# A change to a kernel

A Trainium2 kernel in raw Bass. Each change is traced through the code before it is run; then its result is given, and at the end why.

## The inputs

From the reference program:

~~~python
kernel_name = 'mk_dlrm_tower_d1_rec_r8_d5a166'
~~~

The reference program's inputs, by name, type and shape:

~~~text
dense_ctx: float32 [512, 16]
ids: int32 [512, 40]
tbl_0: float32 [125000, 64]
tbl_1: float32 [1000, 64]
tbl_2: float32 [1000, 64]
tbl_3: float32 [1250, 64]
tbl_4: float32 [1000, 64]
tbl_5: float32 [125000, 64]
tbl_6: float32 [12500, 64]
tbl_7: float32 [12500, 64]
tbl_8: float32 [12500, 64]
tbl_9: float32 [125000, 64]
tbl_10: float32 [12500, 64]
tbl_11: float32 [1000, 64]
tbl_12: float32 [1000, 64]
tbl_13: float32 [12500, 64]
tbl_14: float32 [1250, 64]
tbl_15: float32 [1250, 64]
tbl_16: float32 [1000, 64]
tbl_17: float32 [1000, 64]
tbl_18: float32 [1000, 64]
tbl_19: float32 [1250, 64]
tbl_20: float32 [12500, 64]
tbl_21: float32 [1000, 64]
tbl_22: float32 [1250, 64]
tbl_23: float32 [1250, 64]
tbl_24: float32 [1250, 64]
tbl_25: float32 [1250, 64]
tbl_26: float32 [1250, 64]
tbl_27: float32 [12500, 64]
tbl_28: float32 [1000, 64]
tbl_29: float32 [1250, 64]
tbl_30: float32 [1000, 64]
tbl_31: float32 [1000, 64]
tbl_32: float32 [1000, 64]
tbl_33: float32 [1250, 64]
tbl_34: float32 [1250, 64]
tbl_35: float32 [1250, 64]
tbl_36: float32 [1250, 64]
tbl_37: float32 [1250, 64]
tbl_38: float32 [1250, 64]
tbl_39: float32 [1000, 64]
W_top1: float32 [796, 512]
b_top1: float32 [512]
W_top2: float32 [512, 256]
b_top2: float32 [256]
W_top3: float32 [256, 1]
L0_rec_W: float32 [780, 64, 64]
~~~

## The kernel

This version passes the check below. Lines that stand in the diff are not repeated here, as marked.

~~~python
from contextlib import ExitStack
import numpy as np
import concourse.bass as bass
from concourse import mybir
F32 = mybir.dt.float32
F32R = mybir.dt.float32r
I32 = mybir.dt.int32
ALU = mybir.AluOpType
ACT = mybir.ActivationFunctionType
P = 128
B, F, D = 512, 40, 64
BT = B // P
NPAIR = F // 2
ND = 16
N1, N2 = 512, 256
SEL_ROWS = 32
BANK_TILES = 64
CHUNK_STEPS = 8
SLOTS = 2 * CHUNK_STEPS
RAW, HL, STAT = 3, 2, 3
XB = 3
TR = 125
# ... lines 23 to 49 stand in the diff
    return bank, q, i // across
def z_groups():
    groups, n = [], 0
    while n < NT:
        w = 4 if n // BANK_TILES < NBANK - 1 else 3
        groups.append(list(range(n, n + w)))
        n += w
    return groups
GROUPS = z_groups()
def build(nc, dense_t, ids, ids_t, tables, w_pairs, w1_main, w1_last, w1_dense, b1, w2, b2, w3, out):
    with ExitStack() as ctx:
        def sb(name, shape, dt=F32):
            return ctx.enter_context(nc.sbuf_tensor(name, shape, dt))
        def ps(name, shape):
            return ctx.enter_context(nc.psum_tensor(name, shape, F32))
        def sem(name):
            return ctx.enter_context(nc.semaphore(name))
        idx = sb("idx", [P, BT, F], I32)
        rows = sb("rows", [P, F * BT * D])
        rows_v = rows[:, :].rearrange("p (k q c d) -> p k q c d", k=NPAIR, q=BT, c=2)
        V = sb("V", [P, NPAIR, B])
        VX = sb("VX", [P, 2, B])
        xs = sb("xs", [P, 2, 2, B], F32R)
        X = sb("X", [P, XB, 2, 2, B], F32R)
        wraw = sb("wraw", [P, RAW, SLOTS * D])
        wh = sb("wh", [P, HL, SLOTS * D], F32R)
# ... lines 76 to 93 stand in the diff
        RMAX = max(max(v) for v in PER.values())
        assert all(tables[2 * k + c].shape[0] == TR * PER[k][c] for k in PICKED for c in range(2))
        tab = rows[:, 0:2 * 2 * RMAX * D].rearrange("p (i c n) -> p i c n", i=2, c=2)
        idb = rows[:, 2 * 2 * RMAX * D:2 * 2 * RMAX * D + 4 * B].bitcast(I32).rearrange("p (i c b) -> p i c b", i=2, c=2)
        picked_under = -(-(4 * RMAX * D + 4 * B) // (2 * BT * D))
        one = zT[:, 0:2 * UNITS, :].rearrange("p (u c) b -> p u c b", c=2)
        row0 = sb("row0", [P, 2 * len(PICKED)])
        U = [ps(f"U{i}", [P, 2, B]) for i in range(UB)]
        zp = ps("zp", [P, B])
        T = ps("T", [P, B])
        ids_in = sem("ids_in")
        small_in = sem("small_in")
        w_mlp_in = sem("w_mlp_in")
        ident0, ident_ready = sem("ident0"), sem("ident_ready")
        sel0, sel_ready = sem("sel0"), sem("sel_ready")
        w1_zeroed = sem("w1_zeroed")
        rows_in = [sem(f"rows_in{k}") for k in range(NPAIR)]
        transposed = sem("transposed")
        v_saved, t_saved = sem("v_saved"), sem("t_saved")
        vx_in = sem("vx_in")
        x_low = sem("x_low")
        x_in = [sem(f"x_in{i}") for i in range(XB)]
        row0_ready = sem("row0_ready")
        table_in = [sem(f"table_in{i}") for i in range(2)]
        one_made, one_used = sem("one_made"), sem("one_used")
        raw_in = [sem(f"raw_in{i}") for i in range(RAW)]
        w_high, w_low = sem("w_high"), sem("w_low")
# ... lines 121 to 155 stand in the diff
        @block.gpsimd
        def _(pool):
            pool.memset(ident[:, :], 0.0).then_inc(ident0, 1)
            pool.wait_ge(ident0, 1)
            pool.affine_select(out=ident[:, :], in_=ident[:, :], compare_op=ALU.not_equal, fill=1.0, base=0,
                               pattern=[[-1, P]], channel_multiplier=1).then_inc(ident_ready, 1)
            for i, (k, c) in enumerate((k, c) for k in PICKED for c in range(2)):
                pool.iota(row0[0:TR, i:i + 1], [[0, 1]], base=0, channel_multiplier=PER[k][c],
                          allow_small_or_imprecise_dtypes=True).then_inc(row0_ready, 1)
            pool.wait_ge(ids_in, 16)
            for k in reversed(range(NPAIR)):
                if k in PICKED:
                    continue
                if k == picked_under - 1:
                    pool.wait_ge(one_used, n_units)
                for f in (2 * k, 2 * k + 1):
                    for q in range(BT):
# ... lines 173 to 180 stand in the diff
                i = PICKED.index(k)
                if i >= 2:
                    sp.wait_ge(one_used, units_before[PICKED[i - 1]])
                for c in range(2):
                    sp.dma_start(tab[0:TR, i % 2, c, 0:PER[k][c] * D],
                                 tables[2 * k + c].rearrange("(p r) d -> p (r d)", p=TR)).then_inc(table_in[i % 2], 16)
                sp.dma_start(idb[0:TR, i % 2], ids_t[2 * k:2 * k + 2, :].partition_broadcast(TR)
                             ).then_inc(table_in[i % 2], 16)
            load_tables(PICKED[0])
            sp.dma_start(idx[:, :, :], ids.rearrange("(q p) f -> p q f", p=P)).then_inc(ids_in, 16)
            def load_raw(j):
                if j >= RAW:
                    sp.wait_ge(w_low, j - RAW + 1)
                    sp.wait_ge(w_placed, 4 * (j - RAW + 1))
                sp.dma_start(wraw[:, j % RAW, :], w_pairs[j]).then_inc(raw_in[j % RAW], 16)
            def spread_pair(k):
                a = arrival(k)
                sp.wait_ge(t_saved, a + 1)
                sp.wait_ge(x_low, a + 1)
                if a >= XB:
                    sp.wait_ge(u_done, last_step_of[k + XB] + 1)
                for c in range(2):
                    for half in range(2):
                        sp.dma_start(X[half * D:(half + 1) * D, a % XB, c].bitcast(F32),
                                     xs[c * D:(c + 1) * D, a % 2].bitcast(F32)).then_inc(x_in[a % XB], 16)
# ... lines 206 to 212 stand in the diff
            for j in range(RAW):
                load_raw(j)
            load_tables(PICKED[1])
# ... lines 216 to 222 stand in the diff
                    if x == PICKED[1]:
                        load_tables(PICKED[2])
                    spread_pair(x)
                if what == "B" and x % 2:
                    place_pairs(x // 2)
# ... lines 228 to 238 stand in the diff
            sp.wait_ge(y_out, 16)
        @block.scalar
        def _(act):
            def split_high(j):
                act.wait_ge(raw_in[j % RAW], 16 * (j // RAW + 1))
# ... lines 244 to 260 stand in the diff
                nc.scalar.copy(V[:, k, :], T[:, :]).then_inc(v_saved, 1)
                if a >= 2:
                    act.wait_ge(x_in[(a - 2) % XB], 64 * ((a - 2) // XB + 1))
                nc.scalar.copy(xs[:, a % 2, 0, :], T[:, :]).then_inc(t_saved, 1)
# ... lines 265 to 287 stand in the diff
                save_z(saved)
                saved += 1
            act.wait_ge(small_in, 64)
            for n in range(N1 // P):
                act.wait_ge(h_done, n + 1)
                nc.scalar.activation(h1[:, n, :], U[n // 2][:, n % 2, :], ACT.Relu,
                                     bias=b1_sb[:, n:n + 1]).then_inc(h_saved, 1)
            for n in range(N2 // P):
                act.wait_ge(h_done, N1 // P + n + 1)
                nc.scalar.activation(h2[:, n, :], U[2][:, n, :], ACT.Relu,
                                     bias=b2_sb[:, n:n + 1]).then_inc(h_saved, 1)
            act.wait_ge(y_done, 1)
            nc.scalar.copy(y_sb[0:1, :], T[0:1, :]).then_inc(y_saved, 1)
        @block.vector
        def _(dve):
            def split_low(j):
                dve.wait_ge(w_high, j + 1)
                if j >= HL:
                    dve.wait_ge(w_placed, 4 * (j - HL + 1))
                nc.vector.tensor_tensor(wl[:, j % HL, :], wraw[:, j % RAW, :], wh[:, j % HL, :].bitcast(F32),
                                        ALU.subtract).then_inc(w_low, 1)
            def split_pair(k):
                a = arrival(k)
# ... lines 311 to 331 stand in the diff
                    last = nc.vector.tensor_tensor(p[:, 1, :], u[:, 1, :], VX[:, 0, :], ALU.mult)
                else:
                    m = names[0][1]
                    last = nc.vector.tensor_tensor(p[:, :, :], u[:, :, :],
                                                   V[:, m:m + 1, :].broadcast_to([P, 2, B]), ALU.mult)
                last.then_inc(mult_done, 1)
            nc.vector.memset(sel[:, :], 0.0).then_inc(sel0, 1)
            dve.wait_ge(sel0, 1)
            for q in range(2):
                nc.vector.memset(sel[q * D:(q + 1) * D, SEL_ROWS - 2 + q:SEL_ROWS - 1 + q], 1.0).then_inc(sel_ready, 1)
            def select(k):
                i = PICKED.index(k)
                dve.wait_ge(table_in[i % 2], 48 * (i // 2 + 1))
                if i == 0:
                    dve.wait_ge(row0_ready, 2 * len(PICKED))
                for t in range(max(PER[k])):
                    unit = units_before[k] + t
                    if unit >= UNITS:
                        dve.wait_ge(one_used, unit - UNITS + 1)
                    for c in range(2):
                        if t < PER[k][c]:
                            nc.vector.tensor_scalar(one[0:TR, unit % UNITS, c, :], idb[0:TR, i % 2, c, :],
                                                    row0[0:TR, 2 * i + c:2 * i + c + 1], float(t),
                                                    ALU.subtract, ALU.is_equal).then_inc(one_made, 1)
            waiting = []
            for what, x in order:
                if what == "T":
                    if x in PICKED:
                        select(x)
                    if x == PICKED[0]:
                        for j in range(2):
# ... lines 363 to 374 stand in the diff
        @block.tensor
        def _(pe):
            def transposes(k):
# ... lines 378 to 383 stand in the diff
                        pe.wait_ge(one_made, made_before[k] + sum(min(t + 1, r) for r in PER[k]))
                        for c in range(2):
                            if t < PER[k][c]:
                                last = nc.tensor.matmul(T[c * D:(c + 1) * D, :],
                                                        tab[0:TR, PICKED.index(k) % 2, c, t * D:(t + 1) * D],
                                                        one[0:TR, unit % UNITS, c, :],
                                                        start=t == 0, stop=t == PER[k][c] - 1)
                        last.then_inc(one_used, 1)
                        if t == max(PER[k]) - 1:
                            pe.wait_ge(one_used, unit + 1)
                            nc.tensor.nop().then_inc(transposed, 1)
                    return
                if a == 1:
                    pe.wait_ge(ident_ready, 1)
                pe.wait_ge(rows_in[k], 2 * BT * 16)
                for q in range(BT):
                    last = nc.tensor.transpose(T[:, q * P:(q + 1) * P],
# ... lines 401 to 425 stand in the diff
                    pe.wait_ge(z_saved, bank)
                for n in tiles:
                    _, q, r = z_place(n)
                    s, c = TILES[n]
                    of_quadrant = [m for m in range(bank * BANK_TILES, min(NT, (bank + 1) * BANK_TILES))
# ... lines 431 to 437 stand in the diff
            for what, x in order:
                if what == "T":
# ... lines 440 to 463 stand in the diff
                        pe.wait_ge(h_saved, b + 1)
                    last = nc.tensor.matmul(U[2][:, n, :], w2_sb[:, b, n * P:(n + 1) * P], h1[:, b, :],
                                            start=b == 0, stop=b == N1 // P - 1)
                last.then_inc(h_done, 1)
            pe.wait_ge(t_saved, NPAIR)
            for b in range(N2 // P):
                pe.wait_ge(h_saved, N1 // P + b + 1)
                last = nc.tensor.matmul(T[0:1, :], w3_sb[:, b:b + 1], h2[:, b, :], start=b == 0,
                                        stop=b == N2 // P - 1)
            last.then_inc(y_done, 1)
def laid_out(inputs):
    W = np.asarray(inputs["L0_rec_W"])
# ... lines 476 to 500 stand in the diff
        "ids": np.asarray(inputs["ids"]),
        "ids_t": np.asarray(inputs["ids"]).T,
        **{f"tbl_{f}": np.asarray(inputs[f"tbl_{f}"]) for f in range(F)},
        "w_pairs": w_pairs,
        "w1_main": W1[main].transpose(1, 0, 2),
        "w1_last": W1[last],
        "w1_dense": W1[F * (F - 1) // 2:],
        "b1": np.asarray(inputs["b_top1"]).reshape(N1 // P, P).T,
        "w2": W2.reshape(N1 // P, P, N2).transpose(1, 0, 2),
        "b2": np.asarray(inputs["b_top2"]).reshape(N2 // P, P).T,
        "w3": np.asarray(inputs["W_top3"]).reshape(N2 // P, P).T,
    }
def kernel(**inputs):
    import concourse.bacc as bacc
    from concourse.bass_utils import run_bass_kernel_spmd
    nc = bacc.Bacc("TRN2", target_bir_lowering=False, num_devices=1)
    arrays, aps = {}, {}
    for name, a in laid_out(inputs).items():
        a = np.ascontiguousarray(a)
        arrays[f"in_{name}"] = a
        aps[name] = nc.dram_tensor(f"in_{name}", a.shape, mybir.dt.from_np(a.dtype), kind="ExternalInput").ap()
    out = nc.dram_tensor("out_y", (B, 1), F32, kind="ExternalOutput").ap()
    tables = [aps.pop(f"tbl_{f}") for f in range(F)]
    build(nc, tables=tables, out=out, **aps)
    r = run_bass_kernel_spmd(nc, [arrays], core_ids=[0])
    return r.results[0]["out_y"]
~~~

## The check

Each version is built for the chip and then run in the instruction-level simulator with its race detector on. The run must end, and the outputs must be finite and agree with the reference within bounds. A version can fail by a data race, a semaphore race, a deadlock, NaN or inf, wrong values, a read of memory that it has not written, or a refusal by the build. The simulator fills memory that was never written with NaN and refuses most reads of bytes that still belong to an earlier tile.

## Change 1, to the kernel above

~~~diff
--- before.py
+++ after.py
@@ -23,27 +23,79 @@
 PICKED = [19, 17, 15]
 UNITS = 3
 UB, PB = 3, 4
+ROW_GROUPS = 8
+ROW_SETS = [(12, 14, 16, 18), (8, 9, 10, 11)]
+ROW_FIRST_BLOCK = 9
+ROW_SPACING = 4
+PLACE_AT_ONCE = 1
+ROW_SLACK = 1
+POOL_FROM, POOL_TAKES, POOL_EVERY = 66, 1, 2
+class Step:
+    def __init__(self, k, tiles):
+        self.k, self.tiles = k, tiles
+        self.group = self.i = self.w = self.pairs = None
+        self.on_pool = False
 def plan():
-    blocks = []
+    weights, groups, earliest = [], 0, 0
     for k in reversed(range(NPAIR)):
-        steps = []
-        for m in reversed(range(k + 1, NPAIR)):
-            if k % 2 == 0 and m == k + 1:
-                steps.append([(2 * k, (2 * m, 2 * m + 1), ("pair", m)), (2 * k + 1, (2 * k, 2 * m), ("even", k // 2))])
+        def pair_step(m):
+            return Step(k, [(2 * k + c, (2 * m, 2 * m + 1), ("pair", m)) for c in range(2)])
+        ms = [m for m in reversed(range(k + 1, NPAIR)) if k % 2 or m != k + 1]
+        sets = [s for s in ROW_SETS if k <= ROW_FIRST_BLOCK and s[0] > k]
+        while ms:
+            n = len(weights)
+            if sets and groups < ROW_GROUPS and n % CHUNK_STEPS <= ROW_SLACK and n >= earliest:
+                for i, m in enumerate(sets.pop(0)):
+                    ms.remove(m)
+                    weights.append(pair_step(m))
+                    weights[-1].group, weights[-1].i = groups, i
+                for st in weights[n:]:
+                    st.pairs = [s.tiles[0][2][1] for s in weights[n:]]
+                groups, earliest = groups + 1, n + 4 * ROW_SPACING - 1
             else:
-                steps.append([(2 * k + c, (2 * m, 2 * m + 1), ("pair", m)) for c in range(2)])
+                kept = [m for s in sets for m in s] if groups < ROW_GROUPS else []
+                m = next((m for m in ms if m not in kept), ms[0])
+                sets = [s for s in sets if m not in s]
+                ms.remove(m)
+                weights.append(pair_step(m))
         if k % 2:
-            steps.append([(2 * k + 1, (2 * k - 1, 2 * k), ("odd", k // 2))])
-        blocks.append((k, steps))
-    return blocks
-BLOCKS = plan()
-STEPS = [(k, n, st) for k, steps in BLOCKS for n, st in enumerate(steps)]
-TILES = [(s, c) for s, (_, _, st) in enumerate(STEPS) for c in range(len(st))]
-NS, NT = len(STEPS), len(TILES)
+            weights.append(Step(k, [(2 * k + 1, (2 * k - 1, 2 * k), ("odd", k // 2))]))
+        else:
+            m = k + 1
+            weights.append(Step(k, [(2 * k, (2 * m, 2 * m + 1), ("pair", m)),
+                                    (2 * k + 1, (2 * k, 2 * m), ("even", k // 2))]))
+    assert groups == ROW_GROUPS
+    steps, rows, since = [], [], ROW_SPACING
+    for w, st in enumerate(weights):
+        st.w = w
+        if st.group is not None:
+            rows.append(st)
+        else:
+            steps.append(st)
+            since += 1
+        if rows and since >= ROW_SPACING:
+            steps.append(rows.pop(0))
+            since = 1
+    steps += rows
+    n = 0
+    for s, st in enumerate(steps):
+        if st.group is None and s >= POOL_FROM and all(kind[0] == "pair" for _, _, kind in st.tiles):
+            st.on_pool = n % POOL_EVERY < POOL_TAKES
+            n += 1
+    return weights, steps
+WEIGHTS, STEPS = plan()
+NS = len(STEPS)
+TILES = [(s, c) for s, st in enumerate(STEPS) if st.group is None for c in range(len(st.tiles))]
+NT = len(TILES)
 NCHUNK = NS // CHUNK_STEPS
+NROWBANK = ROW_GROUPS * 16 // P
 NBANK = -(-NT // BANK_TILES)
+NZ = NBANK + NROWBANK
 LAST = NT - (NBANK - 1) * BANK_TILES
-assert NS % CHUNK_STEPS == 0 and NT * 2 == F * (F - 1) // 2 and LAST % 3 == 0
+assert NS % CHUNK_STEPS == 0 and ROW_GROUPS * 16 % P == 0 and LAST % 3 == 0
+assert NT * 2 + ROW_GROUPS * 16 == F * (F - 1) // 2
+def z_index(bank):
+    return bank if bank < NBANK - 1 else NZ - 1
 def z_place(n):
     bank, i = divmod(n, BANK_TILES)
     q, across = (i % 4, 4) if bank < NBANK - 1 else (i % 3, 3)
@@ -76,18 +128,19 @@
         wl = sb("wl", [P, HL, SLOTS * D], F32R)
         wst = sb("wst", [P, STAT, SLOTS, 2 * D], F32R)
         prod = sb("prod", [P, PB, 2, B])
-        zT = sb("zT", [P, NBANK, B])
+        row_prod = sb("row_prod", [P, 2, B])
+        zT = sb("zT", [P, NZ, B])
+        zb = zT[:, NBANK - 1:NBANK - 1 + NROWBANK].rearrange("p n (q z) -> p n q z", q=BT)
         ident = sb("ident", [P, P])
         sel = sb("sel", [P, 2 * SEL_ROWS - 2])
         b1_sb = sb("b1_sb", [P, N1 // P])
         b2_sb = sb("b2_sb", [P, N2 // P])
         w3_sb = sb("w3_sb", [P, N2 // P])
         y_sb = sb("y_sb", [1, B])
-        mlp_fields = (NBANK * N1 + N1 // P * N2) // (BT * D)
-        mlp = rows[:, (F - mlp_fields) * BT * D:]
-        w1_sb = mlp[:, 0:NBANK * N1].rearrange("p (k n) -> p k n", k=NBANK)
-        w2_sb = mlp[:, NBANK * N1:].rearrange("p (k n) -> p k n", k=N1 // P)
-        mlp_pair = (F - mlp_fields) // 2
+        w1_sb = rows[:, 0:NZ * N1].rearrange("p (k n) -> p k n", k=NZ)
+        w2_sb = wraw[:, NCHUNK % RAW, :].rearrange("p (k n) -> p k n", k=N1 // P)
+        assert NZ * N1 <= min(min(s) for s in ROW_SETS) * 2 * BT * D and N1 // P * N2 == SLOTS * D
+        pool_u = rows[:, :].rearrange("p (k n) -> p k n", k=NPAIR)[:, 13:NPAIR:2, :]
         h1 = prod[:, 0:2].rearrange("p a c b -> p (a c) b")
         h2 = prod[:, 2]
         PER = {k: [tables[2 * k + c].shape[0] // TR for c in range(2)] for k in PICKED}
@@ -121,35 +174,72 @@
         w_placed = sem("w_placed")
         u_done = sem("u_done")
         mult_done = sem("mult_done")
+        u_copied, pool_done = sem("u_copied"), sem("pool_done")
+        row_mult, row_summed = sem("row_mult"), sem("row_summed")
+        r_transposed, r_saved = sem("r_transposed"), sem("r_saved")
         z_done = sem("z_done")
         z_saved = sem("z_saved")
         h_done, h_saved = sem("h_done"), sem("h_saved")
         y_done, y_saved, y_out = sem("y_done"), sem("y_saved"), sem("y_out")
+        last_step_of = {st.k: s for s, st in enumerate(STEPS)}
+        first_step_of = {st.k: s for s, st in reversed(list(enumerate(STEPS)))}
+        sum_steps = [s for s, st in enumerate(STEPS) if st.group is None]
+        row_steps = [s for s, st in enumerate(STEPS) if st.group is not None]
+        pool_steps = [s for s, st in enumerate(STEPS) if st.on_pool]
+        dve_steps = [s for s in sum_steps if not STEPS[s].on_pool]
+        sum_number = {s: i for i, s in enumerate(sum_steps)}
+        row_number = {s: i for i, s in enumerate(row_steps)}
+        pool_number = {s: i for i, s in enumerate(pool_steps)}
+        dve_number = {s: i for i, s in enumerate(dve_steps)}
+        last_step_of_chunk = {}
+        for s, st in enumerate(STEPS):
+            j = st.w // CHUNK_STEPS
+            last_step_of_chunk[j] = max(s, last_step_of_chunk.get(j, 0))
+        place_after = {max(CHUNK_STEPS * (j - 2) + 2, last_step_of_chunk.get(j - STAT, -1) + 1): j
+                       for j in range(2, NCHUNK)}
+        R_AT = 8
         order = [("T", NPAIR - 1), ("T", NPAIR - 2)]
-        s = 0
-        for k, steps in BLOCKS:
-            order.append(("B", k))
-            if k >= 2:
-                order.append(("T", k - 2))
-            for _ in steps:
-                order.append(("U", s))
-                s += 1
+        for s, st in enumerate(STEPS):
+            if s == first_step_of[st.k]:
+                order.append(("B", st.k))
+                if st.k >= 2:
+                    order.append(("T", st.k - 2))
+            order.append(("U", s))
+            for bank in range(NROWBANK):
+                if s == min(NS - 1, row_steps[len(row_steps) // NROWBANK * (bank + 1) - 1] + R_AT):
+                    order.append(("R", bank))
         units_before, made_before, n_units, n_made = {}, {}, 0, 0
         for k in PICKED:
             units_before[k], made_before[k] = n_units, n_made
             n_units += max(PER[k])
             n_made += sum(PER[k])
-        last_step_of = {}
-        for s, (k, _, _) in enumerate(STEPS):
-            last_step_of[k] = s
-        first_step_of = {k: last_step_of[k] - len(steps) + 1 for k, steps in BLOCKS}
         step_of_tile = [s for s, _ in TILES]
-        first_tile = {}
+        last_tile = {}
         for n, (s, c) in enumerate(TILES):
-            first_tile.setdefault(s, n)
+            last_tile[s] = n
         group_of_tile = {n: g for g, tiles in enumerate(GROUPS) for n in tiles}
         last_group_of_bank = {n // BANK_TILES: g for g, tiles in enumerate(GROUPS) for n in tiles}
-        Z_LAG = 2
+        Z_LAG, POOL_LAG = 2, 5
+        def summed_by(x):
+            g, begun = 0, sum(s <= x for s in sum_steps)
+            def due(s):
+                if STEPS[s].on_pool:
+                    return s + POOL_LAG <= x or sum_number[s] + PB <= begun
+                return s + Z_LAG <= x
+            while g < len(GROUPS) and all(due(step_of_tile[n]) for n in GROUPS[g]):
+                g += 1
+            return g
+        def wait_u_read(engine, s):
+            if s in row_number:
+                engine.wait_ge(row_mult, 2 * (row_number[s] + 1))
+            elif s in pool_number:
+                engine.wait_ge(u_copied, pool_number[s] + 1)
+            else:
+                engine.wait_ge(mult_done, dve_number[s] + 1)
+        def wait_summed(engine, s):
+            n = sum_number[s] - PB
+            if n >= 0:
+                engine.wait_ge(z_done, group_of_tile[last_tile[sum_steps[n]]] + 1)
         def arrival(k):
             return NPAIR - 1 - k
         block = ctx.enter_context(nc.Block())
@@ -173,8 +263,14 @@
                         pool.indirect_dma_start(rows_v[:, k, q, f % 2, :], None, tables[f],
                                                 bass.IndirectOffsetOnAxis(ap=idx[:, q, f:f + 1], axis=0)
                                                 ).then_inc(rows_in[k], 16)
-            pool.wait_ge(transposed, arrival(mlp_pair) + 1)
-            pool.memset(w1_sb[0:96, NBANK - 1, :], 0.0).then_inc(w1_zeroed, 1)
+            pool.wait_ge(transposed, arrival(NZ - 1) + 1)
+            pool.memset(w1_sb[0:96, NZ - 1, :], 0.0).then_inc(w1_zeroed, 1)
+            for s in pool_steps:
+                i, m = pool_number[s], STEPS[s].tiles[0][2][1]
+                pool.wait_ge(u_copied, i + 1)
+                wait_summed(pool, s)
+                pool.tensor_tensor(prod[:, sum_number[s] % PB], pool_u[:, 2 * (i % 2):2 * (i % 2) + 2, :],
+                                   V[:, m:m + 1, :].broadcast_to([P, 2, B]), ALU.mult).then_inc(pool_done, 1)
         @block.sync
         def _(sp):
             def load_tables(k):
@@ -206,7 +302,8 @@
             def place_pairs(l):
                 sp.wait_ge(v_saved, arrival(2 * l) + 1)
                 if 2 * l + 2 < NPAIR:
-                    sp.wait_ge(mult_done, last_step_of[2 * l + 2] + 1)
+                    even = next(s for s in dve_steps if STEPS[s].tiles[-1][2] == ("even", l + 1))
+                    sp.wait_ge(mult_done, dve_number[even] + 1)
                 for i in range(2):
                     sp.dma_start(VX[0:D, i, :], V[i * D:(i + 1) * D, 2 * l, :]).then_inc(vx_in, 16)
                     sp.dma_start(VX[D:P, i, :], V[0:D, 2 * l + 1, :]).then_inc(vx_in, 16)
@@ -216,7 +313,7 @@
             sp.dma_start(b1_sb[:, :], b1).then_inc(small_in, 16)
             sp.dma_start(b2_sb[:, :], b2).then_inc(small_in, 16)
             sp.dma_start(w3_sb[:, :], w3).then_inc(small_in, 16)
-            sp.dma_start(zT[96:96 + ND, NBANK - 1, :], dense_t).then_inc(small_in, 16)
+            sp.dma_start(zT[96:96 + ND, NZ - 1, :], dense_t).then_inc(small_in, 16)
             load_raw(RAW)
             for what, x in order:
                 if what == "T":
@@ -228,11 +325,14 @@
                 if what == "U" and x % CHUNK_STEPS == 0 and x // CHUNK_STEPS + RAW + 1 < NCHUNK:
                     load_raw(x // CHUNK_STEPS + RAW + 1)
             sp.wait_ge(w1_zeroed, 1)
-            sp.dma_start(w1_sb[:, 0:NBANK - 1, :], w1_main).then_inc(w_mlp_in, 16)
+            sp.wait_ge(transposed, NPAIR)
+            sp.dma_start(w1_sb[:, 0:NZ - 1, :], w1_main).then_inc(w_mlp_in, 16)
             for q in range(3):
                 n = 2 * LAST // 3
-                sp.dma_start(w1_sb[32 * q:32 * q + n, NBANK - 1, :], w1_last[q]).then_inc(w_mlp_in, 16)
-            sp.dma_start(w1_sb[96:96 + ND, NBANK - 1, :], w1_dense).then_inc(w_mlp_in, 16)
+                sp.dma_start(w1_sb[32 * q:32 * q + n, NZ - 1, :], w1_last[q]).then_inc(w_mlp_in, 16)
+            sp.dma_start(w1_sb[96:96 + ND, NZ - 1, :], w1_dense).then_inc(w_mlp_in, 16)
+            sp.wait_ge(w_low, NCHUNK - RAW + 1)
+            sp.wait_ge(w_placed, 4 * (NCHUNK - RAW + 1))
             sp.dma_start(w2_sb, w2).then_inc(w_mlp_in, 16)
             sp.wait_ge(y_saved, 1)
             sp.dma_start(out.rearrange("b o -> o b"), y_sb[0:1, :]).then_inc(y_out, 16)
@@ -244,17 +344,22 @@
                 if j >= HL:
                     act.wait_ge(w_low, j - HL + 1)
                 nc.scalar.copy(wh[:, j % HL, :], wraw[:, j % RAW, :]).then_inc(w_high, 1)
-            def place(j, half, q, part):
+            def place(j, i):
+                q, high = i % 2, i < 2
+                if i == 0 and j >= STAT:
+                    act.wait_ge(u_done, last_step_of_chunk[j - STAT] + 1)
+                if i == 2:
+                    act.wait_ge(w_low, j + 1)
+                half = q if high else 1 - q
+                part = wraw[:, j % RAW, :] if high else wl[:, j % HL, :].bitcast(F32)
                 nc.scalar.copy(wst[half * D:(half + 1) * D, j % STAT, :, q * D:(q + 1) * D],
                                part[q * D:(q + 1) * D, :].rearrange("p (t e) -> p t e", e=D)).then_inc(w_placed, 1)
-            def place_weights(j):
-                if j >= STAT:
-                    act.wait_ge(u_done, CHUNK_STEPS * (j - STAT + 1))
-                for q in range(2):
-                    place(j, q, q, wraw[:, j % RAW, :])
-                act.wait_ge(w_low, j + 1)
-                for q in range(2):
-                    place(j, 1 - q, q, wl[:, j % HL, :].bitcast(F32))
+            def copy_u(s):
+                i = pool_number[s]
+                act.wait_ge(u_done, s + 1)
+                if i >= 2:
+                    act.wait_ge(pool_done, i - 1)
+                nc.scalar.copy(pool_u[:, 2 * (i % 2):2 * (i % 2) + 2, :], U[s % UB][:, :, :]).then_inc(u_copied, 1)
             def save_transposes(k):
                 a = arrival(k)
                 act.wait_ge(transposed, a + 1)
@@ -265,23 +370,30 @@
             def save_z(bank):
                 act.wait_ge(z_done, last_group_of_bank[bank] + 1)
                 n = P if bank < NBANK - 1 else 96
-                nc.scalar.copy(zT[0:n, bank, :], zp[0:n, :]).then_inc(z_saved, 1)
+                nc.scalar.copy(zT[0:n, z_index(bank), :], zp[0:n, :]).then_inc(z_saved, 1)
             for j in range(2):
                 split_high(j)
             for j in range(2):
-                place_weights(j)
-            g, saved = 0, 0
+                for i in range(4):
+                    place(j, i)
+            saved, placing = 0, []
             for what, x in order:
                 if what == "T":
                     save_transposes(x)
+                elif what == "R":
+                    act.wait_ge(r_transposed, x + 1)
+                    nc.scalar.copy(zT[:, NBANK - 1 + x, :], T[:, :]).then_inc(r_saved, 1)
                 elif what == "U":
+                    if x in pool_number:
+                        copy_u(x)
                     if x % CHUNK_STEPS == 0 and x // CHUNK_STEPS + 2 < NCHUNK:
                         split_high(x // CHUNK_STEPS + 2)
-                    if x % CHUNK_STEPS == 2 and x // CHUNK_STEPS + 2 < NCHUNK:
-                        place_weights(x // CHUNK_STEPS + 2)
-                    while g < len(GROUPS) and step_of_tile[GROUPS[g][-1]] <= x - Z_LAG:
-                        g += 1
-                    while saved < NBANK - 1 and last_group_of_bank[saved] < g:
+                    if x in place_after:
+                        placing += [(place_after[x], i) for i in range(4)]
+                    for _ in range(PLACE_AT_ONCE):
+                        if placing:
+                            place(*placing.pop(0))
+                    while saved < NBANK - 1 and last_group_of_bank[saved] < summed_by(x):
                         save_z(saved)
                         saved += 1
             while saved < NBANK:
@@ -311,21 +423,36 @@
                 dve.wait_ge(t_saved, a + 1)
                 nc.vector.tensor_tensor(xs[:, a % 2, 1, :], V[:, k, :], xs[:, a % 2, 0, :].bitcast(F32),
                                         ALU.subtract).then_inc(x_low, 1)
+            def multiply_rows(s):
+                st, i = STEPS[s], row_number[s]
+                m, dm = st.pairs[0], st.pairs[1] - st.pairs[0]
+                bank, at = divmod(16 * st.group + 8 * (st.i // 2), P)
+                dve.wait_ge(u_done, s + 1)
+                for q in range(2):
+                    if i:
+                        dve.wait_ge(row_summed, 2 * i - 1 + q)
+                    nc.vector.tensor_tensor(row_prod[:, q, :].rearrange("p (k n) -> p k n", k=4),
+                                            U[s % UB][:, q, :].rearrange("p (k n) -> p k n", k=4),
+                                            rows_v[:, m:m + 3 * dm + 1:dm, 2 * (st.i % 2) + q].rearrange(
+                                                "p k c d -> p k (c d)"), ALU.mult).then_inc(row_mult, 1)
+                for q in range(2):
+                    dve.wait_ge(row_mult, 2 * i + q + 1)
+                    nc.vector.tensor_reduce(zb[:, bank, 2 * (st.i % 2) + q, at:at + 8],
+                                            row_prod[:, q, :].rearrange("p (n e) -> p n e", e=D),
+                                            mybir.AxisListType.X, ALU.add).then_inc(row_summed, 1)
             def multiply(s):
-                k, n, st = STEPS[s]
-                names = [kind for _, _, kind in st]
+                st = STEPS[s]
+                names = [kind for _, _, kind in st.tiles]
                 dve.wait_ge(u_done, s + 1)
-                if s >= PB:
-                    old = s - PB
-                    dve.wait_ge(z_done, group_of_tile[first_tile[old] + len(STEPS[old][2]) - 1] + 1)
+                wait_summed(dve, s)
                 pairs = [m for name, m in names if name == "pair"]
                 if pairs:
                     dve.wait_ge(v_saved, arrival(min(pairs)) + 1)
                 for name, l in names:
                     if name != "pair":
                         dve.wait_ge(vx_in, 64 * (NPAIR // 2 - l))
-                p, u = prod[:, s % PB], U[s % UB]
-                if len(st) == 1:
+                p, u = prod[:, sum_number[s] % PB], U[s % UB]
+                if len(names) == 1:
                     last = nc.vector.tensor_tensor(p[:, 0, :], u[:, 0, :], VX[:, 1, :], ALU.mult)
                 elif names[1][0] == "even":
                     nc.vector.tensor_tensor(p[:, 0, :], u[:, 0, :], V[:, names[0][1], :], ALU.mult)
@@ -363,12 +490,15 @@
                             split_low(j)
                     waiting.append((x, 1))
                 elif what == "U":
-                    multiply(x)
+                    if x in row_number:
+                        multiply_rows(x)
+                    elif x in dve_number:
+                        multiply(x)
                     if x % CHUNK_STEPS == 0 and x // CHUNK_STEPS + 2 < NCHUNK:
                         split_low(x // CHUNK_STEPS + 2)
                     waiting = [(k, n - 1) for k, n in waiting]
                 due = [k for k, n in waiting if n < 0 or k >= NPAIR - 2
-                       or what == "U" and x == last_step_of[STEPS[x][0]]]
+                       or what == "U" and x == last_step_of[STEPS[x].k]]
                 for k in due:
                     split_pair(k)
                 waiting = [(k, n) for k, n in waiting if k not in due]
@@ -378,6 +508,8 @@
                 a = arrival(k)
                 if a:
                     pe.wait_ge(t_saved, a)
+                if r_before[k]:
+                    pe.wait_ge(r_saved, r_before[k])
                 if k in PICKED:
                     for t in range(max(PER[k])):
                         unit = units_before[k] + t
@@ -401,25 +533,54 @@
                                                rows_v[:, k, q, :, :].rearrange("p c d -> p (c d)"), ident[:, :])
                 last.then_inc(transposed, 1)
             def products(s):
-                k, n, st = STEPS[s]
-                a = arrival(k)
-                chunk = s // CHUNK_STEPS
-                if s % CHUNK_STEPS == 0:
-                    pe.wait_ge(w_placed, 4 * (chunk + 1))
-                if n == 0:
+                st = STEPS[s]
+                k, a, chunk = st.k, arrival(st.k), st.w // CHUNK_STEPS
+                pe.wait_ge(w_placed, 4 * (chunk + 1))
+                if s == first_step_of[k]:
                     pe.wait_ge(x_in[a % XB], 64 * (a // XB + 1))
                 if s >= UB:
-                    pe.wait_ge(mult_done, s - UB + 1)
-                for c, (centre, _, _) in enumerate(st):
-                    slot = 2 * (s % CHUNK_STEPS) + c
-                    for part in range(2):
-                        last = nc.tensor.matmul(U[s % UB][:, c, :], wst[:, chunk % STAT, slot, :],
-                                                X[:, a % XB, centre % 2, part, :], start=part == 0, stop=part == 1)
+                    wait_u_read(pe, s - UB)
+                if st.group is None:
+                    for c, (centre, _, _) in enumerate(st.tiles):
+                        slot = 2 * (st.w % CHUNK_STEPS) + c
+                        for part in range(2):
+                            last = nc.tensor.matmul(U[s % UB][:, c, :], wst[:, chunk % STAT, slot, :],
+                                                    X[:, a % XB, centre % 2, part, :], start=part == 0, stop=part == 1)
+                else:
+                    c = st.i // 2
+                    first = 2 * ((st.w - st.i) % CHUNK_STEPS) + c
+                    for i in range(2):
+                        q = 2 * (st.i % 2) + i
+                        for part in range(2):
+                            last = nc.tensor.matmul(U[s % UB][:, i, :], X[:, a % XB, c, part, q * P:(q + 1) * P],
+                                                    wst[:, chunk % STAT, first:first + 7:2, :],
+                                                    start=part == 0, stop=part == 1)
                 last.then_inc(u_done, 1)
+            def transpose_rows(bank):
+                pe.wait_ge(row_summed, 2 * len(row_steps) // NROWBANK * (bank + 1))
+                pe.wait_ge(t_saved, t_before[bank])
+                if bank:
+                    pe.wait_ge(r_saved, bank)
+                for q in range(BT):
+                    last = nc.tensor.transpose(T[:, q * P:(q + 1) * P], zb[:, bank, q, :], ident[:, :])
+                last.then_inc(r_transposed, 1)
+            t_before, r_before, n_t, n_r = {}, {}, 0, 0
+            for what, x in order:
+                if what == "T":
+                    r_before[x] = n_r
+                    n_t += 1
+                elif what == "R":
+                    t_before[x] = n_t
+                    n_r += 1
             def sums(g):
                 tiles = GROUPS[g]
                 bank = tiles[0] // BANK_TILES
-                pe.wait_ge(mult_done, step_of_tile[tiles[-1]] + 1)
+                of_dve = [dve_number[step_of_tile[n]] for n in tiles if step_of_tile[n] in dve_number]
+                of_pool = [pool_number[step_of_tile[n]] for n in tiles if step_of_tile[n] in pool_number]
+                if of_dve:
+                    pe.wait_ge(mult_done, max(of_dve) + 1)
+                if of_pool:
+                    pe.wait_ge(pool_done, max(of_pool) + 1)
                 if g == 0:
                     pe.wait_ge(sel_ready, 2)
                 if tiles[0] % BANK_TILES == 0 and bank:
@@ -431,7 +592,7 @@
                                    if z_place(m)[1] == q]
                     last = nc.tensor.matmul(zp[SEL_ROWS * q:SEL_ROWS * (q + 1), :],
                                             sel[:, SEL_ROWS - 2 - 2 * r:2 * SEL_ROWS - 2 - 2 * r],
-                                            prod[:, s % PB, c, :], start=n == of_quadrant[0],
+                                            prod[:, sum_number[s] % PB, c, :], start=n == of_quadrant[0],
                                             stop=n == of_quadrant[-1])
                 last.then_inc(z_done, 1)
             g = 0
@@ -440,24 +601,28 @@
                     transposes(x)
                 elif what == "U":
                     products(x)
-                    while g < len(GROUPS) and step_of_tile[GROUPS[g][-1]] <= x - Z_LAG:
+                    while g < summed_by(x):
                         sums(g)
                         g += 1
+                elif what == "R":
+                    transpose_rows(x)
             while g < len(GROUPS):
                 sums(g)
                 g += 1
             pe.wait_ge(w_mlp_in, 16 * 6)
             pe.wait_ge(small_in, 64)
             pe.wait_ge(z_saved, NBANK - 1)
-            pe.wait_ge(mult_done, NS)
+            pe.wait_ge(r_saved, NROWBANK)
+            for s in range(NS - UB, NS):
+                wait_u_read(pe, s)
             for n in range(N1 // P):
-                for b in range(NBANK - 1):
+                for b in range(NZ - 1):
                     nc.tensor.matmul(U[n // 2][:, n % 2, :], w1_sb[:, b, n * P:(n + 1) * P], zT[:, b, :],
                                      start=b == 0, stop=False)
             pe.wait_ge(z_saved, NBANK)
             for n in range(N1 // P):
-                nc.tensor.matmul(U[n // 2][:, n % 2, :], w1_sb[0:96 + ND, NBANK - 1, n * P:(n + 1) * P],
-                                 zT[0:96 + ND, NBANK - 1, :], start=False, stop=True).then_inc(h_done, 1)
+                nc.tensor.matmul(U[n // 2][:, n % 2, :], w1_sb[0:96 + ND, NZ - 1, n * P:(n + 1) * P],
+                                 zT[0:96 + ND, NZ - 1, :], start=False, stop=True).then_inc(h_done, 1)
             for n in range(N2 // P):
                 for b in range(N1 // P):
                     if n == 0:
@@ -476,25 +641,30 @@
     number = {pair: n for n, pair in enumerate(zip(*np.triu_indices(F, k=1)))}
     zeros = np.zeros((D, D), W.dtype)
     w = [[[zeros, zeros] for _ in range(SLOTS)] for _ in range(NCHUNK)]
-    order = []
-    for n, (s, c) in enumerate(TILES):
-        centre, partners, _ = STEPS[s][2][c]
-        for q, j in enumerate(partners):
-            p = number[(min(centre, j), max(centre, j))]
-            w[s // CHUNK_STEPS][2 * (s % CHUNK_STEPS) + c][q] = W[p] if centre < j else W[p].T
-            order.append(p)
+    product = {}
+    for st in WEIGHTS:
+        for c, (centre, partners, _) in enumerate(st.tiles):
+            for q, j in enumerate(partners):
+                p = number[(min(centre, j), max(centre, j))]
+                w[st.w // CHUNK_STEPS][2 * (st.w % CHUNK_STEPS) + c][q] = W[p] if centre < j else W[p].T
+                product[st.w, c, q] = p
     w_pairs = np.array(w).transpose(0, 2, 3, 1, 4).reshape(NCHUNK, P, SLOTS * D)
     W1 = np.asarray(inputs["W_top1"])
-    main = np.zeros((NBANK - 1, P), np.int64)
+    main = np.zeros((NZ - 1, P), np.int64)
     last = np.zeros((3, 2 * LAST // 3), np.int64)
-    for n in range(NT):
+    for n, (s, c) in enumerate(TILES):
         bank, q, r = z_place(n)
         for half in range(2):
-            p = order[2 * n + half]
             if bank < NBANK - 1:
-                main[bank, SEL_ROWS * q + 2 * r + half] = p
+                main[bank, SEL_ROWS * q + 2 * r + half] = product[STEPS[s].w, c, half]
             else:
-                last[q, 2 * r + half] = p
+                last[q, 2 * r + half] = product[STEPS[s].w, c, half]
+    for st in WEIGHTS:
+        if st.group is not None:
+            for c in range(2):
+                for half in range(2):
+                    bank, at = divmod(16 * st.group + 8 * c + 2 * st.i + half, P)
+                    main[NBANK - 1 + bank, at] = product[st.w, c, half]
     W2 = np.asarray(inputs["W_top2"])
     return {
         "dense_t": np.asarray(inputs["dense_ctx"]).T,
~~~

### Trace

1. Diff inventory.
- Plan: `STEPS` splits from `WEIGHTS`. Row groups, delayed row steps and pool steps are added.
- Buffers: `row_prod` is new. `zT` is sized by `NZ`, and `zb` lies inside it. `w1_sb` moves to the front of `rows`, `w2_sb` to `wraw`, and `pool_u` uses `rows` pairs 13, 15, 17, 19.
- Semaphores: `u_copied`, `pool_done`, `row_mult`, `row_summed`, `r_transposed`, `r_saved`.
- Pool: memset position and a multiply loop.
- Sync: `place_pairs` wait and MLP loads.
- Scalar: placement one piece at a time, `copy_u`, the R copy.
- Vector: `multiply_rows`, `wait_summed`.
- Tensor: row products, `transpose_rows`, sums waits, final waits.
- Host: `product`, `main`, `last`.

2. Counts. Blocks 19 to 10 use weights 0 to 49, and all blocks give 200, so `NCHUNK`=25. For k=9, weights 50 to 55 take the six unkept pairs, and at 56 (56%8=0) group 0 starts with `earliest`=71. k=8 misses its chance at 67. k=7 starts at 72. The remaining groups start at 88, 104, 120 (set B, k=4), 136, 152 and 168. That makes 8 groups. `NT`=390-64=326, `NBANK`=6, `LAST`=6, `NROWBANK`=1, `NZ`=7, and 652+128=780. The assertions hold.

3. Step order. At 56, `since`>=4 places weight 56. Positions 57 to 59 hold 60, 61, 62, and 57 lands at 60, 58 at 64, 59 at 68. Each later group repeats this, so row steps stand at 56, 60, ..., 180. Every group starts at offset 0 in its chunk, so `first:first+7:2` is c, c+2, c+4, c+6, all inside 16 slots.

4. Can `place_after` lose a chunk through equal keys? A group chunk ends at 8(j-3)+12, so chunk j gets key 8(j-2)+5; the others get 8(j-2)+2. Keys are distinct and ascending. Chunk 10 is placed at 69 to 72 and first used at 78 (weight 80). Chunk 24 is placed at 181 to 184 and used at 192. The i==0 wait for chunk 10 is `u_done`>=69, and step 68 needs only chunk 7. `split_low(12)` at 80 waits 44 placements, chunks 0 to 10, complete at 72. No loss, no cycle.

5. X slots. Row steps run past the next block's start: k=6 ends at 100 although k=5 starts at 97. `spread_pair(3)` waits `last_step_of[6]+1`=101, which covers the late row step. Scalar's T(1) at 126 needs that spread, long after 101. The late read is protected.

6. Row arithmetic. Each matmul has X as the 128-column stationary operand and four 128-column weight slots moving, hence 512 fp32, one bank. The contraction is the same high/low sum as before. `rows_v[:, 12:19:2, q]` gives 12, 14, 16, 18; set B gives 8:12:1. Reduction yields eight values ordered pair, half, at 16g+8c, equal to host `16*group+8*c+2*i+half`. i=0,1 cover batch quarters 0 to 3 for c=0, and i=2,3 for c=1, so all 128 columns of each quarter of `zb` are written.

7. `row_prod` reuse: for i=1, q=0 the wait is `row_summed`>=1, the first reduce of i=0; q=1 waits 2. Reduces wait `row_mult` 2i+q+1. Both directions carry an explicit semaphore, as the Trainium skill's Vector page says the DRAIN does not make a same-engine read-after-write safe.

8. `zb` is `zT` index 5, also under `one` (indices 0 to 5). Who reads `one` last? The matmuls for pairs 19, 17, 15, all before step 56; the reduce follows `u_done`>=57 and matmuls complete in order. The R copy overwrites `zb` after `r_transposed`. R comes at 188, after 20 transposes; PE waits `row_summed`=64 and `t_saved`=20, so T is free.

9. `rows` reuse. `w1_sb` covers pairs 0 to 6 (3584<=4096). Memset of pair 6 waits `transposed`>=14; the DMAs wait `transposed`>=20. Row reads use pairs 8 and above. `pool_u` pair 13 was transposed long before step 66. `w2_sb` is `wraw` slot 1, last used by chunk 22; waits `w_low`>=23 and `w_placed`>=92 cover it. `w_mlp_in` receives 1+3+1+1=6 increments, matching 16*6.

10. Pool path. `copy_u` is a ScalarE PSUM read to SBUF, and the pool multiply touches SBUF only. Copy i waits `pool_done`>=i-1, so the copy from i-2 is consumed. V has no explicit wait on pool. Is it ordered? Scalar wrote V earlier in its strict FIFO (the Trainium skill's tensor-engine page), and `u_done` descends from `x_in`, which follows `t_saved` of a later pair. Ordered.

11. `prod` slots and circular waits. A writer numbered N waits for the group holding N-4, which can reach N-2 when odd steps misalign tiles. If N-2 is a pool step, it is due at begun=N+2, one sum step later, at most x+2. For U, products x+1 and x+2 wait only for readers of x-2 and x-1, so PE reaches the sum before needing U of x. Among the sums, Pool N-2 waits only for the group of N-6. No cycle there. For `z_saved`, scalar's `copy_u` waits on pool step about N-4, whose group around N-8 is already summed.

12. U reuse by `wait_u_read` names the real reader of s-3 in each class: two `row_mult` per row step, `u_copied`, or `mult_done` by `dve_number`. The final loop waits on 197 to 199. VX refill waits on the actual even step, always a vector step.

13. Space in bytes per partition: idx 640, rows 40960, V 40960, VX 4096, xs 8192, X 24576, wraw 12288, wh and wl 16384, wst 24576, prod 16384, row_prod 4096, zT 14336, ident 512, sel 248, small weights 32, y_sb 2048, row0 24. Total 210352, under the 208 KiB (212992) the Trainium skill's SBUF page gives as approximately usable. PSUM: 6+1+1=8 banks.

14. Weighing. The riskiest new access is the pool write into the shared `prod` ring, closed by `wait_summed` together with the begun clause in `due`. Delayed row steps reading old X and `wst` slots are closed by `last_step_of` and `last_step_of_chunk`. No fault was found; remaining doubt lies in the narrow space margin and the density of cross-engine waits. The forecast is a pass.

Verdict before the run: it passes the check (chance of passing: 85 in 100).

### Result

The version passed the check.

## Why change 1 passed

A near version deadlocked:

~~~text
DeadlockException: Deadlock detected!
simulate(): machine quiescent with 14 timeline(s) still parked — deadlock:
  Core 0: PE waits for DVE, DVE waits for PE.
  Core 0: PE is stuck at I-3341 (Matmult, kernel.py:544): mult_done (Sem148) is 75 and must be >= 76. DVE I-1947 (TensorTensor, kernel.py:456) would add 1, but comes 2 instructions after I-1945, where DVE is stuck; 44 more instructions would add to it.
  Core 0: DVE is stuck at I-1945 (EventSemaphore, just before kernel.py:455): z_done (Sem155) is 39 and must be >= 40. PE I-3350 (Matmult, kernel.py:590) would add 1, but comes 8 instructions after I-3341, where PE is stuck; 42 more instructions would add to it.
[cut]
~~~

From that version to this one:

~~~diff
--- before.py
+++ after.py
@@ -222,7 +222,10 @@
         Z_LAG, POOL_LAG = 2, 5
         def summed_by(x):
-            g = 0
-            while g < len(GROUPS) and all(s + (POOL_LAG if STEPS[s].on_pool else Z_LAG) <= x
-                                          for s in {step_of_tile[n] for n in GROUPS[g]}):
+            g, begun = 0, sum(s <= x for s in sum_steps)
+            def due(s):
+                if STEPS[s].on_pool:
+                    return s + POOL_LAG <= x or sum_number[s] + PB <= begun
+                return s + Z_LAG <= x
+            while g < len(GROUPS) and all(due(step_of_tile[n]) for n in GROUPS[g]):
                 g += 1
             return g
~~~

The easiest place to break is the four-slot `prod` ring. Sum writer N waits in `wait_summed` for the group holding N-4, and a misaligned group also holds a tile of N-2. If N-2 is on Pool and N on Vector, PE must issue that group before it needs N's own read of U.

The near version made a Pool step due only at `s + POOL_LAG`. Recounting from the code, `z_done` 40 closes tiles 156 to 159, from steps 90, 91 and 93. Step 93 is a Pool step, so that group came after `products(98)`. With `UB` = 3, `products(98)` waits for step 95's reader, DVE number 75, hence `mult_done` >= 76. Step 95 itself waits for `z_done` >= 40. It is an "even" step with two multiplies, which fits I-1947 coming two after I-1945.

The line `sum_number[s] + PB <= begun` cuts this cycle. Step 93 has sum number 83 and is due at `begun` = 87, which is x = 97 (96 is a row step). For U, `products(97)` needs only step 94's reader. In general N-2 falls due at sum step N+1, at most x+2, while U of x is first needed at x+3. The rule comes from the code; the message confirms both waits.

The trace in hindsight. The forecast was right. Step 11 decided it: it found that the group can reach N-2, put the due point at `begun` = N+2, and compared that with the U slots, which is the margin the near version lacked. Steps 2 to 4 recount correctly: 200 weights, row steps 56 to 180, chunk 10 placed at 69 to 72. Step 13's sum of 210352 bytes is also right. Step 11's scalar part ("about N-4", "around N-8") is an estimate rather than a count. The pass settles step 14's doubts about the space margin and the cross-engine waits for the build and simulator; a chip run is not run.

To carry over. When some steps of a shared product ring move to a slower engine and their sums are delayed, check that each group a ring writer waits for is issued on PE before the first product that needs that writer's U slot, including groups misaligned by one-tile steps and the spacing made by row steps.
